# A change to a kernel

A Trainium2 kernel in raw Bass. Each change is traced through the code before it is run; then its result is given, and at the end why.

## The inputs

From the reference program:

~~~python
kernel_name = 'mk_adj_preln_d2_adj_r2_e2e5a5'
~~~

The reference program's inputs, by name, type and shape:

~~~text
x: float32 [32, 256, 128]
adj: float32 [256, 256]
L0_gnn_W1: float32 [128, 128]
L0_gnn_b1: float32 [128]
L0_gnn_W2: float32 [128, 128]
L0_gnn_b2: float32 [128]
L1_gnn_Wg0: float32 [128, 128]
L1_gnn_bg0: float32 [128]
L1_gnn_Wg1: float32 [128, 128]
L1_gnn_bg1: float32 [128]
L1_gnn_Wih: float32 [4, 512, 128]
L1_gnn_Whh: float32 [4, 512, 128]
L1_gnn_bih: float32 [4, 512]
L1_gnn_bhh: float32 [4, 512]
~~~

## The kernel

This version passes the check below. Parts that the changes do not touch are left out, as marked.

~~~python
from contextlib import ExitStack
import concourse.bass as bass
from concourse import mybir
F32 = mybir.dt.float32
BF16 = mybir.dt.bfloat16
ALU = mybir.AluOpType
ACT = mybir.ActivationFunctionType
AX = mybir.AxisListType
# ... lines 9 to 14 stand in the diff
N_SKIP = 4
GATE = {"i": 0, "f": 1, "g": 2, "o": 3}
def gnn_kernel(nc, x, adj, W1, b1, W2, b2, Wg0, bg0, Wg1, bg1, Wih, Whh, bih, bhh, out):
    BATCH, N, D = x.shape
    NB = N // P
    K = N - 1
    WIDE_STEPS = P - 1
# ... lines 22 to 48 left out
    with ExitStack() as ctx:
        def sb(name, shape, dt=F32):
            return ctx.enter_context(nc.sbuf_tensor(name, shape, dt))
        def sem(name):
            return ctx.enter_context(nc.semaphore(name))
        bank = [ctx.enter_context(nc.psum_tensor(f"bank{i}", [P, 512], F32)) for i in range(8)]
        ident = sb("ident", [P, NB, N]); below = sb("below", [P, NB, N]); ones = sb("ones", [P, P])
# ... lines 56 to 62 left out
        O = sb("O", [P, NB, BATCH, D])
# ... lines 64 to 70 left out
        rowsum_T = sb("rowsum_T", [1, N])
        stats = sb("stats", [P, NB, BATCH, 6]); mv = sb("mv", [P, NB, BATCH, 2]); rstd = sb("rstd", [P, NB, BATCH])
        stats2 = sb("stats2", [P, NB, BATCH, 6]); mv2 = sb("mv2", [P, NB, BATCH, 2]); rstd2 = sb("rstd2", [P, NB, BATCH])
# ... lines 74 to 86 stand in the diff
        o_rows = O[:].rearrange("p b a d -> p (b a d)").rearrange("p (r n) -> p r n", n=N)
        RVT, QT, Yn, IP = (o_rows[:, i:i + 2] for i in (24, 26, 28, 30))
        QTp = PmT
        dbc = sb("dbc", [P, N]); ne2 = sb("ne2", [P, N + 1])
        gl = sb("gl", [P, N]); gh = sb("gh", [P, N]); off = sb("off", [P, N]); bnd = sb("bnd", [P, 8])
        lam = sb("lam", [P, PTS]); pa = sb("pa", [P, PTS]); pm = sb("pm", [P, PTS]); pr = sb("pr", [P, PTS])
# ... lines 93 to 98 stand in the diff
        mid = o_rows[:, 15:18].rearrange("p r (i w) -> p (r i) w", w=PTS)
        cnt = sb("cnt", [P, LANES]); lo = sb("lo", [P, LANES]); junk3 = sb("junk3", [P, LANES, 64]); lamj = sb("lamj", [P, 2])
        dl4, q4, r4, gam, delta, aa, bb, zl, zr = (o_rows[:, i:j] for i, j in (
            (0, 4), (4, 8), (8, 12), (12, 14), (14, 16), (16, 18), (18, 20), (20, 22), (22, 24)))
        gmin = sb("gmin", [P, 2]); z = sb("z", [P, 2, N]); ssq = sb("ssq", [P, 2]); zn = sb("zn", [P, 2]); rn = sb("rn", [P, 2])
        nn4 = o_rows[:, 12:16]
        SEGS = 4 * (N // CH)
        uv = o_rows[:, 16:25].rearrange("p r n -> p (r n)")[:, 0:SEGS * 2 * (CH + 2)].rearrange("p (c e i) -> p c e i", e=2, i=CH + 2)
# ... lines 107 to 114 left out
        nbs = drow
        Zk, U, UT = Gs, A, V
# ... lines 117 to 124 left out
        HT = O[:].rearrange("p b a d -> p (b a d)").rearrange("p (a n) -> p a n", n=N)
        h_rows = H[:].rearrange("p b a d -> p (b a d)").rearrange("p (r n) -> p r n", n=N)
        gates = h_rows[:, 0:4 * SLOTS].rearrange("p (q g) n -> p q g n", g=4)
# ... lines 128 to 137 stand in the diff
            third_rdy gate_ps gate_act cell_rdy tanh_rdy h_rdy ig_rdy tr_ps out_add out_dma""".split()}
        block = ctx.enter_context(nc.Block())
        def halves(t):
# ... lines 141 to 184 left out
        def _(pool):
            g = nc.gpsimd
            for t, val in ((ident, 0.0), (ones, 1.0), (below, 1.0)):
                g.memset(t[:], val).then_inc(S["consts"], 1)
            pool.wait_ge(S["consts"], 3)
            g.affine_select(out=ident[:], in_=ident[:], compare_op=ALU.not_equal, fill=1.0, base=0,
# ... lines 191 to 197 stand in the diff
            for i, o in enumerate((0, ROWS)):
                pool.wait_ge(S["consts"], 11 + 2 * i)
                g.iota(grid[o:o + ROWS], pattern=[[1, WIDTH[0]]], base=0, channel_multiplier=WIDTH[0], allow_small_or_imprecise_dtypes=True).then_inc(S["consts"], 1)
                pool.wait_ge(S["consts"], 12 + 2 * i)
                g.iota(tau_col[o:o + ROWS], pattern=[[2 * ROWS, LANES]], base=1 - N, channel_multiplier=2, allow_small_or_imprecise_dtypes=True).then_inc(S["consts"], 1)
            pool.wait_ge(S["consts"], 15)
            for o in range(2):
                for i in range(2):
# ... lines 206 to 239 stand in the diff
                elif i == 1:
                    pool.wait_ge(act, 2)
                    g.affine_select(out=Pm[:], in_=Gs[:], compare_op=ALU.is_gt, fill=0.0, base=0,
                                    pattern=[[-P, NB], [1, N]], channel_multiplier=-1).then_inc(me, 1)
                elif i == 2:
                    pool.wait_ge(act, 4)
                    g.tensor_tensor(RT[:], ident[:], PmT[:], ALU.subtract).then_inc(me, 1)
                    g.tensor_tensor(MT[:], ident[:], PmT[:], ALU.add).then_inc(me, 1)
                elif i < 17 and i % 2 == 1:
                    r = (i - 3) // 2
                    pool.wait_ge(act, 5 + 3 * r)
                    g.tensor_tensor(IP[:], ident[:], Pm[:], ALU.add).then_inc(me, 1)
                elif i == 18:
                    pool.wait_ge(act, 27)
                    g.tensor_tensor(Yn[:], Yn[:], ident[:], ALU.add).then_inc(me, 1)
                    pool.wait_ge(me, 12)
                    g.tensor_tensor(Yn[:], Yn[:], ident[:], ALU.add).then_inc(me, 1)
                elif i == 21:
                    pool.wait_ge(act, 30)
                    g.tensor_tensor(QTp[:].rearrange("p b (r i) -> p b i r", r=2), QT[:].rearrange("p b (i r) -> p b i r", r=2),
                                    ident[:].rearrange("p b (i r) -> p b i r", r=2), ALU.add).then_inc(me, 1)
# ... lines 261 to 265 left out
            for gr in range(SETS):
                pool.wait_ge(S["h_rdy"], UNITS.index((gr, (2, 1, None), SLOTS - 1)) + 1)
                rows = slice(2 * SLOTS * gr, 2 * SLOTS * (gr + 1))
# ... lines 269 to 273 left out
        def _(act):
            a = nc.scalar.activation
            act.wait_ge(S["adjT_rdy"], 1)
            for j in range(NB):
                a(adjT[:, j].rearrange("p (r b i) -> p b i r", r=2, b=NB), bank[6][:, j * N:(j + 1) * N].rearrange("p (b i r) -> p b i r", b=NB, r=2),
                  ACT.Copy).then_inc(S["adjT_cp"], 1)
            act.wait_ge(S["deg_rdy"], 1)
# ... lines 281 to 297 stand in the diff
                if 1 <= i <= 21:
                    act.wait_ge(S["wy_pe"], i)
# ... lines 300 to 303 left out
                elif 3 <= i <= 16:
                    if i % 2 == 1:
                        act.wait_ge(S["wy_pool"], 4 + (i - 3) // 2)
# ... lines 307 to 319 left out
            for s in range(SWEEPS):
                w = WIDTH[s]
                for c in range(NCH):
                    u = s * NCH + c
                    for h in range(2):
                        act.wait_ge(S["poly_half"], 2 * u + h + 1)
                        if u:
                            act.wait_ge(S["chg_ready"], 2 * u + h - 1)
                        o = 8 * h
                        a(sgn[:, o + 1:o + 9, 0:w], poly[:, o + 2:o + 10, 0:w], ACT.Sign).then_inc(S["sgn_ready"], 1)
                    act.wait_ge(S["chg_ready"], 2 * u + 1)
                    if c + 1 < NCH:
                        a(sgn[:, 0, 0:w], poly[:, CH + 1, 0:w], ACT.Sign).then_inc(S["sgn_carry"], 1)
                    else:
                        a(sgn[:, 0], unit_row, ACT.Sign).then_inc(S["sgn_carry"], 1)
                    if 1 <= u <= 21:
                        wy(u)
                    if 22 <= u < 24:
                        for q in range(4):
                            act.wait_ge(S["wlt_ps"], 4 * (u - 22) + q + 1)
                            a(WlT[:, u - 22, q], bank[4 + q % 2][:].rearrange("p (g d) -> p g d", g=4), ACT.Copy).then_inc(S["wlt_cp"], 1)
                act.wait_ge(S["ends_ps"], s + 1)
                a(down[:, :, 0:w], bank[6][:, 0:2 * w].rearrange("p (i w) -> p i w", w=w), ACT.Copy).then_inc(S["down_cp"], 1)
            for c in range(PAIRS + 1):
# ... lines 344 to 348 left out
                if c >= 1:
                    e = c - 1
                    act.wait_ge(S["hw_ps"], e + 1)
                    a(H[:, :, 2 * e:2 * e + 2].rearrange("p b a d -> p a b d"), bank[4 + e % 2][:].rearrange("p (a b d) -> p a b d", a=2, b=NB),
                      ACT.Copy).then_inc(S["hw_cp"], 1)
            act.wait_ge(S["z_norm"], 1)
            a(zn[:], ssq[:], ACT.Sqrt).then_inc(S["z_root"], 1)
            act.wait_ge(S["zt_ps"], 1)
            a(Zk[:], halves(bank[1][:]), ACT.Copy).then_inc(S["zt_cp"], 1)
            act.wait_ge(S["u_ps"], 1)
            a(U[:], halves(bank[2][:]), ACT.Copy).then_inc(S["u_cp"], 1)
            act.wait_ge(S["u_ps"], 2)
            a(UT[:], halves(bank[3][:]), ACT.Copy).then_inc(S["u_cp"], 1)
            for c in range(PAIRS + 5):
                if c < PAIRS:
# ... lines 364 to 366 left out
                    a(hid[:, c % 2], bank[c % 2][:], ACT.Relu, bias=bias_col[:, 0:1]).then_inc(S["l0_hids"], 1)
                if c >= 4 and c % 2 == 0 and (c - 4) // 2 < GROUPS:
                    gr = (c - 4) // 2
                    act.wait_ge(S["ln2_stats"], gr + 1)
                    a(rstd2[:, :, 4 * gr:4 * gr + 4], mv2[:, :, 4 * gr:4 * gr + 4, 1], ACT.Sqrt).then_inc(S["ln2_root"], 1)
# ... lines 372 to 376 left out
            for c in range(PAIRS):
                act.wait_ge(S["l1_agg"], c + 1)
                a(aggs[:, c % 2], bank[c % 2][:], ACT.Copy).then_inc(S["l1_aggs"], 1)
                act.wait_ge(S["l1_ys"], c + 1)
                a(H[:, :, 2 * c:2 * c + 2], H[:, :, 2 * c:2 * c + 2], ACT.Relu).then_inc(S["l1_y"], 1)
            for c in range(PAIRS):
                act.wait_ge(S["l1_agg2"], c + 1)
                a(aggs[:, c % 2], bank[4 + c % 2][:], ACT.Copy).then_inc(S["l1_agg2s"], 1)
# ... lines 385 to 406 left out
        def _(pe):
            mm = nc.tensor.matmul
            idf = ident[:, 0, 0:P]
# ... lines 410 to 414 left out
            def tr256(dst, src):
                for b in range(NB):
                    for j in range(NB):
                        last = nc.tensor.transpose(bank[dst][:, j * N + b * P:j * N + (b + 1) * P], src[:, b, j * P:(j + 1) * P], idf)
                return last
            pe.wait_ge(S["adj_in"], 16)
            pe.wait_ge(S["consts"], 5)
            for b in range(NB):
                for j in range(NB):
                    last = nc.tensor.transpose(bank[6][:, j * N + b * P:j * N + (b + 1) * P], adj_sb[:, b, j::NB], idf)
            last.then_inc(S["adjT_rdy"], 1)
            for j in range(NB):
                for b in range(NB):
                    last = mm(bank[0][:, j:j + 1], adj_sb[:, b, j * P:(j + 1) * P], ones[:, 0:1], start=(b == 0), stop=(b == 1))
            last.then_inc(S["colsum"], 1)
            pe.wait_ge(S["diag_rdy"], 1)
            for b in range(NB):
                last = mm(bank[1][:, 0:N], ones[:], tmp[:, b, :], start=(b == 0), stop=(b == 1))
# ... lines 433 to 459 stand in the diff
                    pe.wait_ge(pool, 1)
                    mm256(1, Vh, Vh)
# ... lines 462 to 491 left out
            for s in range(SWEEPS):
                w = WIDTH[s]
                for c in range(NCH):
# ... lines 495 to 507 left out
                    if c == 0 and s:
                        pe.wait_ge(S["sweep_used"], s)
                    for h in range(2):
                        pe.wait_ge(S["chg_ready"], 2 * u + h + 1)
# ... lines 512 to 514 left out
                        last.then_inc(S["sweep_ps"], 1)
                pe.wait_ge(S["ends_in"], s + 1)
                for o in range(2):
                    last = mm(bank[6 + o][:, 0:2 * w], sel[:, o].rearrange("p a r -> p (a r)"), poly[:, 0:2, 0:w], start=True, stop=True)
                last.then_inc(S["ends_ps"], 1)
                if s == 0:
                    pe.wait_ge(S["loc_in"], 1)
# ... lines 522 to 524 left out
                    last.then_inc(S["loc_ps"], 1)
            pe.wait_ge(S["ln_norm"], NB * BATCH)
            pe.wait_ge(S["wy_act"], 30)
# ... lines 528 to 547 left out
            pe.wait_ge(S["down_cp"], SWEEPS)
# ... lines 549 to 555 left out
            mm(bank[5][:, N:2 * N], bg1row[:], rowsum_T[:], start=True, stop=True).then_inc(S["bgm_ps"], 1)
# ... lines 557 to 562 left out
            pe.wait_ge(S["wy_pool"], 14)
# ... lines 564 to 610 left out
            for c in range(PAIRS + 1):
# ... lines 612 to 616 left out
                if c >= 1:
# ... lines 618 to 621 left out
                    mm(bank[6 + e % 2][:], Wg1s[:], aggs[:, e % 2], start=True, stop=True).then_inc(S["l1_z_ps"], 1)
# ... lines 623 to 657 left out
        def _(dve):
            v = nc.vector
            n_link = [0]
            def link(ins):
                n_link[0] += 1
                ins.then_inc(S["dve_link"], 1)
                dve.wait_ge(S["dve_link"], n_link[0])
# ... lines 665 to 667 left out
            tt, ts, stt = v.tensor_tensor, v.tensor_scalar, v.scalar_tensor_tensor
            dve.wait_ge(S["adj_in"], 16)
            dve.wait_ge(S["consts"], 5)
            link(v.tensor_reduce(rs[:], adj_sb[:], AX.X, ALU.add))
            link(tt(tmp[:], adj_sb[:], ident[:], ALU.mult))
            link(v.tensor_reduce(dg[:], tmp[:], AX.X, ALU.add))
            link(tt(rs[:], rs[:], dg[:], ALU.subtract))
# ... lines 675 to 678 left out
            ts(deg[:], deg[:], TINY, None, ALU.max).then_inc(S["deg_rdy"], 1)
            dve.wait_ge(S["root0"], 1)
            link(v.reciprocal(dinv[:], sq[:]))
            link(tt(dinv[:], dinv[:], pos[:], ALU.mult))
            for b in range(NB):
                ins = ts(tmp[:, b], ident[:, b], dinv[:, b:b + 1], None, ALU.mult)
# ... lines 685 to 690 stand in the diff
            ins.then_inc(S["lap_rdy"], 1)
            dve.wait_ge(S["lt_rdy"], 1)
# ... lines 693 to 700 stand in the diff
                if n < 0:
                    return
                if n == 0:
                    dve.wait_ge(S["x_in"], 32)
                if n < 64:
                    v.bn_stats(stats[:, b, i, :], X[:, b, i, :])
                elif n < 128:
                    ins = v.bn_aggr(mv[:, b, i, :], stats[:, b, i, :])
                    if n == 127:
                        link(ins)
                        ts(mv[:, :, :, 1], mv[:, :, :, 1], EPS, None, ALU.add).then_inc(S["ln_stats"], 1)
                elif n == 134:
                    dve.wait_ge(S["ln_root"], 1)
                    v.reciprocal(stats[:, :, :, 0], rstd[:]).then_inc(S["ln_rstd"], 1)
                elif 140 <= n < 204:
                    b, i = divmod(n - 140, BATCH)
# ... lines 717 to 804 stand in the diff
            link(tt(gl[:, 1:N], gl[:, 1:N], off[:, 0:N - 1], ALU.subtract))
            link(v.tensor_reduce(bnd[:, 0:1], gh[:], AX.X, ALU.max))
            link(v.tensor_reduce(bnd[:, 1:2], gl[:], AX.X, ALU.min))
            link(tt(bnd[:, 2:3], bnd[:, 0:1], bnd[:, 1:2], ALU.subtract))
            link(ts(bnd[:, 2:3], bnd[:, 2:3], 1e-6, None, ALU.max))
            link(ts(bnd[:, 2:3], bnd[:, 2:3], 1.0 / SPAN, None, ALU.mult))
            link(v.reciprocal(bnd[:, 7:8], bnd[:, 2:3]))
# ... lines 812 to 814 left out
            link(stt(out=bnd[:, 5:6], in0=bnd[:, 1:2], scalar=-1.0, in1=bnd[:, 0:1], op0=ALU.mult, op1=ALU.max))
            link(ts(bnd[:, 5:6], bnd[:, 5:6], bnd[:, 7:8], 8 * 2.0 ** -24, ALU.mult, ALU.mult))
            v.tensor_copy(dbh[0:ROWS], dbc[0:ROWS, 0:STEPS])
            v.tensor_copy(dbh[ROWS:P], dbc[ROWS:P, N - 1:N - 1 - STEPS:-1])
            v.tensor_copy(neh[0:ROWS], ne2[0:ROWS, 0:STEPS])
            link(v.tensor_copy(neh[ROWS:P], ne2[ROWS:P, N:N - STEPS:-1]))
# ... lines 821 to 823 left out
            def changes(n, w):
                dve.wait_ge(S["sgn_ready"], n + 1)
                if n % 2 == 0 and n:
                    dve.wait_ge(S["sgn_carry"], n // 2)
                if n >= 2:
                    dve.wait_ge(S["sweep_ps"], n - 1)
                o = 8 * (n % 2)
                tt(chg[:, o:o + 8, 0:w], sgn[:, o + 1:o + 9, 0:w], sgn[:, o:o + 8, 0:w], ALU.mult).then_inc(S["chg_ready"], 1)
            for s in range(SWEEPS):
# ... lines 833 to 835 left out
                else:
# ... lines 837 to 841 left out
                    dve.wait_ge(S["sgn_ready"], 2 * s * NCH)
                v.memset(poly[:, 0], 0.0)
                link(v.memset(poly[:, 1], 1.0))
                for c in range(NCH):
                    u = s * NCH + c
                    for i in range(CH):
                        k = CH * c + i
                        if u and i % 8 == 0:
                            dve.wait_ge(S["sgn_ready"], 2 * u - 1 + i // 8)
                        if u and i == 8:
                            dve.wait_ge(S["sgn_carry"], u)
# ... lines 853 to 858 left out
                        else:
                            ins.then_inc(S["poly_half"], 1)
                            dve.wait_ge(S["poly_half"], 2 * u + i // 8 + 1)
# ... lines 862 to 873 left out
                ins.then_inc(S["ends_in"], 1)
                changes(2 * (s + 1) * NCH - 1, w)
                dve.wait_ge(S["down_cp"], s + 1)
# ... lines 877 to 887 left out
                dve.wait_ge(S["sweep_ps"], 2 * (s + 1) * NCH)
                v.tensor_reduce(shift_sum[:, 0:w], bank[0][:].rearrange("p (g i) -> p i g", i=w), AX.X, ALU.add).then_inc(S["sweep_used"], 1)
                dve.wait_ge(S["sweep_used"], s + 1)
                link(tt(shift_sum[:, 0:w], shift_sum[:, 0:w], m3, ALU.add))
                if s == 0:
# ... lines 893 to 896 left out
                    tt(ind0, ind0, ind1, ALU.subtract).then_inc(S["loc_in"], 1)
                    dve.wait_ge(S["loc_ps"], 1)
                    for j in range(LANES):
                        link(ts(junk3[:, j], bank[7][:, j * P:j * P + w], tau_col[:, j:j + 1], None, ALU.is_lt, ALU.add, accum_out=cnt[:, j:j + 1]))
                        link(tt(cnt[:, j:j + 1], cnt[:, j:j + 1], bank[7][:, j * P + w:j * P + w + 1], ALU.mult))
                        link(stt(out=cnt[:, j:j + 1], in0=bank[7][:, j * P + w + 1:j * P + w + 2], scalar=float(w), in1=cnt[:, j:j + 1], op0=ALU.mult, op1=ALU.add))
                else:
                    for j in range(LANES):
                        link(ts(junk3[:, j, 0:f], shift_sum[:, j * f:(j + 1) * f], tau_col[:, j:j + 1], None, ALU.is_lt, ALU.add, accum_out=cnt[:, j:j + 1]))
                link(ts(cnt[:], cnt[:], -1.0, 0.0, ALU.add, ALU.max))
                base = bnd[:, 3:4].to_broadcast([P, LANES]) if s == 0 else lo[:]
                link(stt(out=lo[:], in0=cnt[:], scalar=step, in1=base, op0=ALU.mult, op1=ALU.add))
            half_step = bnd[:, 6:7]
            link(ts(half_step, step, 0.5, None, ALU.mult))
            for o in range(2):
                rows = slice(o * ROWS, (o + 1) * ROWS)
                ins = ts(lamj[rows, :], lo[rows, o:LANES:2], bnd[rows, 6:7], bnd[rows, 2:3], ALU.add, ALU.mult)
            link(ins)
            inv = bnd[:, 7:8]
# ... lines 916 to 922 stand in the diff
            dve.wait_ge(S["wy_pe"], 21)
            for e in range(2):
# ... lines 925 to 928 left out
            def wide(m, i):
                return m[:, :, i:i + 1].to_broadcast([P, SEGS, 2])
# ... lines 931 to 1054 left out
            for c in range(1, PAIRS + 2):
                if c <= PAIRS:
                    e = c - 1
                    dve.wait_ge(S["l0_o"], e + 1)
                    tt(O[:, :, 2 * e:2 * e + 2, :], bank[4 + e % 2][:].rearrange("p (a b d) -> p b a d", a=2, b=NB),
                       b2bc[:].unsqueeze(1).unsqueeze(1).to_broadcast([P, NB, 2, D]), ALU.add).then_inc(S["l0_os"], 1)
# ... lines 1061 to 1079 left out
            for e in range(PAIRS):
                dve.wait_ge(S["l1_y_ps"], e + 1)
                tt(H[:, :, 2 * e:2 * e + 2, :], bank[2 + e % 2][:].rearrange("p (a b d) -> p b a d", a=2, b=NB),
                   bg0m[:].unsqueeze(2).to_broadcast([P, NB, 2, D]), ALU.add).then_inc(S["l1_ys"], 1)
            for e in range(PAIRS):
                dve.wait_ge(S["l1_z_ps"], e + 1)
                tt(HT[:, 2 * e:2 * e + 2, :], bank[6 + e % 2][:].rearrange("p (a n) -> p a n", a=2),
                   bg1m[:].unsqueeze(1).to_broadcast([P, 2, N]), ALU.add).then_inc(S["l1_zs"], 1)
            def hidden(w):
# ... lines 1089 to 1099 left out
                elif t == p - 1:
                    dst = window(c, p, t, part)
                    a2 = 1 if part is not None else 2
                    tt(dst, og.rearrange("p (a w) -> p a w", a=a2), th.rearrange("p (a w) -> p a w", a=a2), ALU.mult).then_inc(S["h_rdy"], 1)
# ... lines 1104 to 1146 left out
~~~

## The check

Each version is built for the chip and then run in the instruction-level simulator with its race detector on. The run must end, and the outputs must be finite and agree with the reference within bounds. A version can fail by a data race, a semaphore race, a deadlock, NaN or inf, wrong values, a read of memory that it has not written, or a refusal by the build. The simulator fills memory that was never written with NaN and refuses most reads of bytes that still belong to an earlier tile.

## Change 1, to the kernel above

~~~diff
--- before.py
+++ after.py
@@ -9,6 +9,7 @@
 P = 128
 TINY = 1e-30
 E2_MIN = 1e-20
+SEED = 1e-15
 BIG = 1e15
 MINOR_MIN = 1e-25
 EPS = 1e-5
@@ -74,13 +75,12 @@
         A = sb("A", [P, NB, N]); V = sb("V", [P, NB, N]); tmp = sb("tmp", [P, NB, N])
         deg = sb("deg", [P, 2]); rs = sb("rs", [P, 2]); dg = sb("dg", [P, 2]); dinv = sb("dinv", [P, 2]); pos = sb("pos", [P, 2])
         drow = sb("drow", [P, N]); sq = sb("sq", [P, 2])
-        xcol = sb("xcol", [P, NB, 1]); root = sb("root", [P, 1]); half = sb("half", [P, 1])
-        negbeta = sb("negbeta", [P, N]); cc = sb("cc", [P, N]); g1 = sb("g1", [P, 1])
-        vrow2 = sb("vrow2", [P, 2, N]); urow = sb("urow", [P, N]); junk = sb("junk", [P, N]); junk2 = sb("junk2", [P, 3, N])
-        dot = sb("dot", [P, 1]); ncv = sb("ncv", [P, 2]); y = sb("y", [P, 2]); pcol = sb("pcol", [P, 2, 1])
-        alpha = sb("alpha", [P, 1]); sigma = sb("sigma", [P, 1]); t0 = sb("t0", [P, 2, 1]); t1 = sb("t1", [P, 2, 1])
-        ncp = sb("ncp", [P, 2]); ncvm = sb("ncvm", [P, 2]); pm1 = sb("pm1", [P, 2]); pvc = sb("pvc", [P, 2])
-        sigt = sb("sigt", [P, 1]); vt = sb("vt", [P, 2, 1])
+        root = sb("root", [P, 1]); absx = sb("absx", [P, 1]); sgm = sb("sgm", [P, 1]); half = sb("half", [P, 1])
+        NG = sb("NG", [P, N, 2]); RC = sb("RC", [P, N, 2]); sh = sb("sh", [P, N])
+        vrow2 = sb("vrow2", [P, 2, N]); junk2 = sb("junk2", [P, 2, N])
+        y = sb("y", [P, 2]); ym = sb("ym", [P, 2]); tm = sb("tm", [P, 2]); npc = sb("npc", [P, 2])
+        xm = sb("xm", [P, 2]); cx = sb("cx", [P, 2]); cV = sb("cV", [P, 2]); ccV = sb("ccV", [P, 2]); cnp = sb("cnp", [P, 2]); zc = sb("zc", [P, 2])
+        gq = sb("gq", [P, 1]); w1 = sb("w1", [P, 1]); pv = sb("pv", [P, 1]); vt = sb("vt", [P, 2])
         Vh = sb("Vh", [P, NB, N]); VT = sb("VT", [P, NB, N]); sc = sb("sc", [P, N])
         Gs = sb("Gs", [P, NB, N]); Pm = sb("Pm", [P, NB, N]); PmT = sb("PmT", [P, NB, N])
         RT = sb("RT", [P, NB, N]); MT = sb("MT", [P, NB, N]); Rm = sb("Rm", [P, NB, N])
@@ -93,6 +93,7 @@
         sgn = sb("sgn", [P, CH + 1, PTS], BF16); chg = sb("chg", [P, CH, PTS], BF16)
         unit_row = ones[:, 0:PTS]
         shift_sum = sb("shift_sum", [P, PTS + 1])
+        R = o_rows[:, 18:24].rearrange("p r n -> p (r n)").rearrange("p (b k j) -> p b k j", b=NB, j=3)
         poly = o_rows[:, 0:9].rearrange("p r (i w) -> p (r i) w", w=PTS)
         ind0, ind1 = (o_rows[:, i:i + 2].rearrange("p r n -> p (r n)") for i in (10, 12))
         down = o_rows[:, 14:15].rearrange("p r (i w) -> p (r i) w", w=PTS)
@@ -128,10 +129,10 @@
         cell, hst, ig, tc = (h_rows[:, (4 + i) * SLOTS:(5 + i) * SLOTS] for i in range(4))
         S = {n: sem(n) for n in """x_in adj_in w_in b_in lw_in consts dve_link colsum deg_rdy root0 diag_rdy drow_rdy lap_rdy
             lt_rdy adjT_rdy adjT_cp wlt_ps wlt_cp biases
-            x_ready xrow_act xrow_dve sigma_ready root_ready vrow_ready half_ready beta_ready g1_ready c_ready y_ready
-            p_ready vel_ready half_upd t1_ready t0_ready low_upd y01_ready y0_ready sigt_ready pool_link ncv_ready pm_ready pvc_ready ncp_ready prow_ready dot_ready u_ready upd
+            x_ready xrow_dve xrow_act sig_ready root_ready abs_ready sgm_ready g1_ready vrow_ready y_part y01_ready y_done half_ready pb_ready np_ready c_ready
+            xm_ready vt_ready v_ready cv_ready ccv_ready cnp_ready ym_ready t_ready a00_ready sy_ready nprow_ready cx_ready gq_ready w1_ready pv_ready z_ready a_half low_upd upd s_hist d0_ready seed_rdy half_upd
             ln_stats ln_root ln_rstd ln_norm
-            wy_act wy_pool wy_pe d_rows d_rdy poly_half sgn_ready chg_ready sweep_ps sweep_used ends_in ends_ps down_cp loc_in loc_ps sgn_carry
+            wy_act wy_pool wy_pe poly_half sgn_ready chg_ready sweep_ps sweep_used ends_in ends_ps down_cp loc_in loc_ps sgn_carry
             z_norm z_root z_signed zt_ps zt_cp u_ps u_cp
             hT_ps hT_cp hw_ps hw_cp l0_agg l0_hids l1_y_ps l1_z_ps l0_o l0_os l0_y l0_x ln2_stats ln2_root ln2_norm ln2_relu
             l1_agg l1_aggs l1_y l1_ys l1_agg2 l1_agg2s l1_z l1_zs bgm_ps
@@ -191,7 +192,7 @@
                             pattern=[[P, NB], [-1, N]], channel_multiplier=1).then_inc(S["consts"], 1)
             g.affine_select(out=below[:], in_=below[:], compare_op=ALU.is_gt, fill=0.0, base=0,
                             pattern=[[P, NB], [-1, N]], channel_multiplier=1).then_inc(S["consts"], 1)
-            for t, val in ((negbeta, 0.0), (cc, 1.0), (V, 0.0), (sgn, 1.0)):
+            for t, val in ((NG, 0.0), (RC, 1.0), (V, 0.0), (sgn, 1.0)):
                 g.memset(t[:], val).then_inc(S["consts"], 1)
             g.iota(fine[:], pattern=[[1, FINE]], base=0, channel_multiplier=0, allow_small_or_imprecise_dtypes=True).then_inc(S["consts"], 1)
             g.iota(tau_row[:], pattern=[[2 * ROWS, LANES], [0, 2], [2, ROWS]], base=1 - N, channel_multiplier=0, allow_small_or_imprecise_dtypes=True).then_inc(S["consts"], 1)
@@ -206,34 +207,35 @@
                     g.tensor_copy(sel[:, o, i], ident[:, 0, o * ROWS:(o + 1) * ROWS]).then_inc(S["consts"], 1)
             pool.wait_ge(S["consts"], 19)
             g.tensor_tensor(fold[:], sel[:, 0], sel[:, 1], ALU.add).then_inc(S["consts"], 1)
+            g.tensor_copy(R[:, :, 0:K, 1], ident[:, :, 1:N]).then_inc(S["consts"], 1)
+            g.tensor_scalar(R[:, :, 0:K, 2], ident[:, :, 1:N], 2.0, None, ALU.mult).then_inc(S["consts"], 1)
             for k in range(K):
                 c0 = k + 1
                 b0 = 0 if k < P - 1 else 1
-                nb, c, vrow = negbeta[:, k:k + 1], cc[:, k:k + 1], vrow2[:, k % 2]
-                if k:
-                    pool.wait_ge(S["upd"], k)
-                else:
-                    pool.wait_ge(S["half_upd"], 1)
-                if k + 1 < K:
-                    g.tensor_tensor(t0[:, b0:2], A[:, b0:2, c0:c0 + 1], below[:, b0:2, c0:c0 + 1], ALU.mult).then_inc(S["t0_ready"], 1)
-                pool.wait_ge(S["sigma_ready"], k + 1)
-                g.tensor_scalar(sigt[:], sigma[:], TINY, None, ALU.max).then_inc(S["sigt_ready"], 1)
-                pool.wait_ge(S["beta_ready"], k + 1)
-                g.tensor_scalar(vt[:, b0:2], ident[:, b0:2, c0:c0 + 1], nb, None, ALU.mult).then_inc(S["pool_link"], 1)
-                pool.wait_ge(S["pool_link"], 2 * k + 1)
-                g.tensor_tensor(V[:, b0:2, k:k + 1], vt[:, b0:2], xcol[:, b0:2], ALU.add).then_inc(S["pool_link"], 1)
-                pool.wait_ge(S["p_ready"], k + 1)
-                g.tensor_tensor(pm1[:, b0:2], pcol[:, b0:2, 0], below[:, b0:2, c0], ALU.mult).then_inc(S["pm_ready"], 1)
-                pool.wait_ge(S["pm_ready"], k + 1)
-                pool.wait_ge(S["vel_ready"], k + 1)
-                pool.wait_ge(S["c_ready"], k + 1)
-                g.tensor_scalar(pvc[:, b0:2], pm1[:, b0:2], vrow[:, c0:c0 + 1], c, ALU.mult, ALU.mult).then_inc(S["pvc_ready"], 1)
-                pool.wait_ge(S["pvc_ready"], k + 1)
-                g.tensor_tensor(t1[:, b0:2, 0], t0[:, b0:2, 0], pvc[:, b0:2], ALU.subtract).then_inc(S["t1_ready"], 1)
+                w = 2 - b0
+                pb, c = NG[:, k, 0:1].to_broadcast([P, w]), RC[:, k, 1:2].to_broadcast([P, w])
+                x, bs = R[:, b0:2, k, 0], slice(b0, 2)
+                last = k + 1 == K
+                pool.wait_ge(S["x_ready"], k + 1)
+                if not last:
+                    g.tensor_tensor(xm[:, bs], x, below[:, bs, c0], ALU.mult).then_inc(S["xm_ready"], 1)
+                pool.wait_ge(S["pb_ready"], k + 1)
+                g.tensor_tensor(vt[:, bs], ident[:, bs, c0], pb, ALU.mult).then_inc(S["vt_ready"], 1)
+                pool.wait_ge(S["vt_ready"], k + 1)
+                g.tensor_tensor(V[:, bs, k], x, vt[:, bs], ALU.subtract).then_inc(S["v_ready"], 1)
+                if not last:
+                    pool.wait_ge(S["c_ready"], k + 1)
+                    pool.wait_ge(S["v_ready"], k + 1)
+                    g.tensor_tensor(cV[:, bs], V[:, bs, k], c, ALU.mult).then_inc(S["cv_ready"], 1)
+                    pool.wait_ge(S["cv_ready"], k + 1)
+                    g.tensor_tensor(ccV[:, bs], cV[:, bs], c, ALU.mult).then_inc(S["ccv_ready"], 1)
+                    pool.wait_ge(S["np_ready"], k + 1)
+                    g.tensor_tensor(cnp[:, bs], npc[:, bs], c, ALU.mult).then_inc(S["cnp_ready"], 1)
             def wy(i):
                 act, me = S["wy_act"], S["wy_pool"]
                 if i == 0:
                     pool.wait_ge(act, 1)
+                    pool.wait_ge(S["v_ready"], K)
                     for b in range(NB):
                         ins = g.tensor_tensor(Vh[:, b], V[:, b], sc[:], ALU.mult)
                     ins.then_inc(me, 1)
@@ -281,17 +283,38 @@
             a(sq[:], deg[:], ACT.Sqrt).then_inc(S["root0"], 1)
             for k in range(K):
                 c0 = k + 1
+                bl = (0, 1) if k < P - 1 else (1,)
                 vrow = vrow2[:, k % 2]
-                act.wait_ge(S["xrow_act"], k + 1)
-                a(junk[:, c0:N], bank[3][:, c0:N], ACT.Square, accum_out=sigma[:]).then_inc(S["sigma_ready"], 1)
-                act.wait_ge(S["sigma_ready"], k + 1)
-                a(root[:], sigma[:], ACT.Sqrt).then_inc(S["root_ready"], 1)
-                a(vrow[:, c0:N], bank[3][:, c0:N], ACT.Copy).then_inc(S["vrow_ready"], 1)
+                last = k + 1 == K
+                act.wait_ge(S["sig_ready"], k + 1)
+                a(root[:], bank[0][:, 0:1], ACT.Sqrt, scale=4.0).then_inc(S["root_ready"], 1)
+                a(absx[:], bank[0][:, 1:2], ACT.Abs, scale=0.5).then_inc(S["abs_ready"], 1)
+                a(sgm[:], bank[0][:, 0:1], ACT.Copy).then_inc(S["sgm_ready"], 1)
+                act.wait_ge(S["root_ready"], k + 1)
+                act.wait_ge(S["abs_ready"], k + 1)
+                act.wait_ge(S["sgm_ready"], k + 1)
+                a(NG[:, k, 1:2], absx[:], ACT.Identity, scale=root[:], bias=sgm[:]).then_inc(S["g1_ready"], 1)
+                if not last:
+                    act.wait_ge(S["xrow_act"], k + 1)
+                    a(vrow[:, c0 + 1:N], bank[3][:, c0 + 1:N], ACT.Copy).then_inc(S["vrow_ready"], 1)
+                    act.wait_ge(S["y_done"], k + 1)
+                    for b in bl:
+                        ins = a(ym[:, b:b + 1], y[:, b:b + 1], ACT.Identity, scale=below[:, b, c0:c0 + 1])
+                    ins.then_inc(S["ym_ready"], 1)
+                    act.wait_ge(S["ym_ready"], k + 1)
+                    act.wait_ge(S["c_ready"], k + 1)
+                    for b in bl:
+                        ins = a(tm[:, b:b + 1], ym[:, b:b + 1], ACT.Identity, scale=RC[:, k, 0:1], bias=tmp[:, b, c0 + 1:c0 + 2])
+                    ins.then_inc(S["t_ready"], 1)
+                    act.wait_ge(S["pv_ready"], k + 1)
+                else:
+                    act.wait_ge(S["sy_ready"], k + 1)
+                a(sh[:, k:k + 1], bank[7][:, 0:1], ACT.Copy).then_inc(S["s_hist"], 1)
                 if k == P + 64:
                     act.wait_ge(S["ln_stats"], 1)
                     a(rstd[:], mv[:, :, :, 1], ACT.Sqrt).then_inc(S["ln_root"], 1)
             act.wait_ge(S["c_ready"], K)
-            a(sc[:], cc[:], ACT.Sqrt).then_inc(S["wy_act"], 1)
+            a(sc[:], RC[:, :, 1], ACT.Sqrt).then_inc(S["wy_act"], 1)
             def evac(dst, src, scale=1.0):
                 a(dst[:], halves(bank[src][:]), ACT.Copy, scale=scale).then_inc(S["wy_act"], 1)
             def wy(i):
@@ -433,27 +456,45 @@
             last.then_inc(S["drow_rdy"], 1)
             pe.wait_ge(S["lap_rdy"], 1)
             tr256(2, A).then_inc(S["lt_rdy"], 1)
+            pe.wait_ge(S["half_upd"], 1)
+            pe.wait_ge(S["consts"], 22)
+            mm(bank[2][:, 0:1], ident[:, 0, 0:1].to_broadcast([P, P]), A[:, 0, 0:1], start=True, stop=True).then_inc(S["d0_ready"], 1)
             for k in range(K):
+                c0 = k + 1
                 bl = (0, 1) if k < P - 1 else (1,)
+                last = k + 1 == K
                 pe.wait_ge(S["x_ready"], k + 1)
-                to = ((3, "xrow_act"), (4, "xrow_dve"))
-                for dst, s_ in (to[::-1] if k < WIDE_STEPS else to):
+                for b in bl:
+                    ins = nc.tensor.transpose(bank[4][:, b * P:(b + 1) * P], R[:, b, k, 0:1].to_broadcast([P, P]), idf)
+                ins.then_inc(S["xrow_dve"], 1)
+                for b in bl:
+                    ins = mm(bank[0][:, 0:2], R[:, b, k, 0:1].to_broadcast([P, P]), R[:, b, k, 0:2], start=(b == bl[0]), stop=(b == 1))
+                ins.then_inc(S["sig_ready"], 1)
+                if not last:
+                    if k:
+                        pe.wait_ge(S["vrow_ready"], k)
                     for b in bl:
-                        last = nc.tensor.transpose(bank[dst][:, b * P:(b + 1) * P], xcol[:, b, :].to_broadcast([P, P]), idf)
-                    last.then_inc(S[s_], 1)
+                        ins = nc.tensor.transpose(bank[3][:, b * P:(b + 1) * P], R[:, b, k, 0:1].to_broadcast([P, P]), idf)
+                    ins.then_inc(S["xrow_act"], 1)
                 if k < P - 1:
                     if k:
                         pe.wait_ge(S["low_upd"], k)
-                    mm(bank[6][:, 0:1], A[:, 1, 0:P], xcol[:, 1, :], start=True, stop=True).then_inc(S["y01_ready"], 1)
-                pe.wait_ge(S["p_ready"], k + 1)
+                    mm(bank[6][:, 0:1], A[:, 1, 0:P], R[:, 1, k, 0:1], start=True, stop=True).then_inc(S["y01_ready"], 1)
+                if not last:
+                    if k:
+                        pe.wait_ge(S["upd"], k)
+                    mm(bank[1][:, 0:1], ident[:, c0 // P, c0:c0 + 1].to_broadcast([P, P]), A[:, c0 // P, c0:c0 + 1], start=True, stop=True).then_inc(S["a00_ready"], 1)
+                pe.wait_ge(S["y_done"], k + 1)
+                if k:
+                    pe.wait_ge(S["s_hist"], k)
                 for b in bl:
-                    last = nc.tensor.transpose(bank[5][:, b * P:(b + 1) * P], pcol[:, b, :].to_broadcast([P, P]), idf)
-                last.then_inc(S["prow_ready"], 1)
-            pe.wait_ge(S["consts"], 20)
-            pe.wait_ge(S["d_rows"], 1)
-            for b in range(NB):
-                last = mm(bank[5][:, 0:N], ones[:], tmp[:, b, :], start=(b == 0), stop=(b == 1))
-            last.then_inc(S["d_rdy"], 1)
+                    ins = mm(bank[7][:, 0:3], y[:, b:b + 1].to_broadcast([P, P]), R[:, b, k, :], start=(b == bl[0]), stop=(b == 1))
+                ins.then_inc(S["sy_ready"], 1)
+                if not last:
+                    pe.wait_ge(S["np_ready"], k + 1)
+                    for b in bl:
+                        ins = nc.tensor.transpose(bank[5][:, b * P:(b + 1) * P], npc[:, b:b + 1].to_broadcast([P, P]), idf)
+                    ins.then_inc(S["nprow_ready"], 1)
             def wy(i):
                 act, pool, me = S["wy_act"], S["wy_pool"], S["wy_pe"]
                 if i == 1:
@@ -685,6 +726,7 @@
             ins.then_inc(S["diag_rdy"], 1)
             dve.wait_ge(S["drow_rdy"], 1)
             link(v.tensor_copy(drow[:], bank[1][:, 0:N]))
+            ts(tmp[:], ident[:], SEED, None, ALU.mult).then_inc(S["seed_rdy"], 1)
             for b in range(NB):
                 link(stt(out=A[:, b], in0=ident[:, b], scalar=rs[:, b:b + 1], in1=adj_sb[:, b], op0=ALU.mult, op1=ALU.subtract))
                 ins = stt(out=A[:, b], in0=A[:, b], scalar=dinv[:, b:b + 1], in1=drow[:], op0=ALU.mult, op1=ALU.mult)
@@ -693,8 +735,9 @@
             link(tt(A[:], A[:], halves(bank[2][:]), ALU.add))
             ts(A[:], A[:], 0.5, None, ALU.mult).then_inc(S["half_upd"], 1)
             dve.wait_ge(S["half_upd"], 1)
-            dve.wait_ge(S["consts"], 20)
+            dve.wait_ge(S["consts"], 22)
             NORM_AT = P
+            halves_done = [0]
             def norm1(k, h):
                 n = 2 * (k - NORM_AT) + h
                 b, i = divmod(n % (NB * BATCH), BATCH)
@@ -717,88 +760,93 @@
                     if n == 140:
                         dve.wait_ge(S["ln_rstd"], 1)
                     ts(H[:, b, i], X[:, b, i], mv[:, b, i, 0:1], stats[:, b, i, 0:1], ALU.subtract, ALU.mult).then_inc(S["ln_norm"], 1)
-            tt(xcol[:], A[:, :, 0:1], below[:, :, 0:1], ALU.mult).then_inc(S["x_ready"], 1)
+            link(tt(R[:, :, 0, 0], A[:, :, 0], below[:, :, 0], ALU.mult))
+            dve.wait_ge(S["seed_rdy"], 1)
+            tt(R[:, :, 0, 0], R[:, :, 0, 0], tmp[:, :, 1], ALU.add).then_inc(S["x_ready"], 1)
             for k in range(K):
                 c0 = k + 1
                 b0 = 0 if k < P - 1 else 1
-                bl = range(b0, 2)
-                xr = bank[4]
-                nb, c, vrow = negbeta[:, k:k + 1], cc[:, k:k + 1], vrow2[:, k % 2]
-                norm1(k, 0)
+                bl, bs, w = range(b0, 2), slice(b0, 2), 2 - b0
+                last = k + 1 == K
+                xr, vrow = bank[4], vrow2[:, k % 2]
+                pb, prn, c = NG[:, k, 0:1], RC[:, k, 0:1], RC[:, k, 1:2]
                 dve.wait_ge(S["xrow_dve"], k + 1)
-                ts(half[:], xr[:, c0:c0 + 1], 0.0, 0.5, ALU.is_ge, ALU.subtract).then_inc(S["half_ready"], 1)
                 if k:
                     dve.wait_ge(S["upd"], k)
                 for b in bl:
                     e = P if b == 0 else N
                     ins = v.tensor_tensor_reduce(out=junk2[:, b, c0:e], in0=A[:, b, c0:e], in1=xr[:, c0:e], scale=1.0, scalar=0.0,
                                                  op0=ALU.mult, op1=ALU.add, accum_out=y[:, b:b + 1])
-                    ins.then_inc(S["y_ready"], 1)
-                    if b == (1 if k < WIDE_STEPS else b0):
-                        dve.wait_ge(S["root_ready"], k + 1)
-                        dve.wait_ge(S["half_ready"], k + 1)
-                        ts(nb, root[:], half[:], 2.0, ALU.mult, ALU.mult).then_inc(S["beta_ready"], 1)
+                    if b0 == 0:
+                        ins.then_inc(S["y_part"], 1)
+                if b0 == 1:
+                    ins.then_inc(S["y_done"], 1)
+                ts(half[:], xr[:, c0:c0 + 1], 0.0, 0.5, ALU.is_lt, ALU.subtract).then_inc(S["half_ready"], 1)
                 if b0 == 0:
-                    dve.wait_ge(S["y_ready"], 2 * k + 1)
                     dve.wait_ge(S["y01_ready"], k + 1)
-                    stt(out=y[:, 0:1], in0=bank[6][:, 0:1], scalar=below[:, 0, k:k + 1], in1=y[:, 0:1], op0=ALU.mult, op1=ALU.add).then_inc(S["y0_ready"], 1)
-                dve.wait_ge(S["beta_ready"], k + 1)
-                if b0 == 0:
-                    dve.wait_ge(S["sigt_ready"], k + 1)
-                    stt(out=g1[:], in0=xr[:, c0:c0 + 1], scalar=nb, in1=sigt[:], op0=ALU.mult, op1=ALU.add).then_inc(S["g1_ready"], 1)
-                    dve.wait_ge(S["y0_ready"], k + 1)
-                dve.wait_ge(S["y_ready"], k + 1 + min(k + 1, P - 1))
-                stt(out=pcol[:, b0:2, :], in0=A[:, b0:2, c0:c0 + 1], scalar=nb, in1=y[:, b0:2].unsqueeze(2), op0=ALU.mult, op1=ALU.add).then_inc(S["p_ready"], 1)
-                if b0 == 1:
-                    dve.wait_ge(S["sigt_ready"], k + 1)
-                    stt(out=g1[:], in0=xr[:, c0:c0 + 1], scalar=nb, in1=sigt[:], op0=ALU.mult, op1=ALU.add).then_inc(S["g1_ready"], 1)
+                    dve.wait_ge(S["y_part"], 2 * (k + 1))
+                    stt(out=y[:, 0:1], in0=bank[6][:, 0:1], scalar=below[:, 0, k:k + 1], in1=y[:, 0:1], op0=ALU.mult, op1=ALU.add).then_inc(S["y_done"], 1)
+                norm1(k, 0)
+                dve.wait_ge(S["root_ready"], k + 1)
+                dve.wait_ge(S["half_ready"], k + 1)
+                tt(pb, root[:], half[:], ALU.mult).then_inc(S["pb_ready"], 1)
+                dve.wait_ge(S["pb_ready"], k + 1)
+                dve.wait_ge(S["y_done"], k + 1)
+                if not last:
+                    stt(out=npc[:, bs], in0=A[:, bs, c0], scalar=pb, in1=y[:, bs], op0=ALU.mult, op1=ALU.subtract).then_inc(S["np_ready"], 1)
                 dve.wait_ge(S["g1_ready"], k + 1)
-                v.reciprocal(c, g1[:]).then_inc(S["c_ready"], 1)
+                v.reciprocal(RC[:, k, :], NG[:, k, :]).then_inc(S["c_ready"], 1)
+                if last:
+                    break
+                dve.wait_ge(S["xm_ready"], k + 1)
+                dve.wait_ge(S["c_ready"], k + 1)
+                tt(cx[:, bs], xm[:, bs], c.to_broadcast([P, w]), ALU.mult).then_inc(S["cx_ready"], 1)
+                dve.wait_ge(S["sy_ready"], k + 1)
+                ts(gq[:], bank[7][:, 0:1], prn, bank[7][:, 1:2], ALU.mult, ALU.subtract).then_inc(S["gq_ready"], 1)
+                dve.wait_ge(S["a00_ready"], k + 1)
+                ts(w1[:], bank[1][:, 0:1], pb, bank[7][:, 2:3], ALU.mult, ALU.subtract).then_inc(S["w1_ready"], 1)
+                dve.wait_ge(S["t_ready"], k + 1)
+                dve.wait_ge(S["cx_ready"], k + 1)
+                dve.wait_ge(S["gq_ready"], k + 1)
+                stt(out=R[:, bs, k + 1, 0], in0=cx[:, bs], scalar=gq[:], in1=tm[:, bs], op0=ALU.mult, op1=ALU.subtract, reverse1=True).then_inc(S["x_ready"], 1)
+                dve.wait_ge(S["w1_ready"], k + 1)
+                ts(pv[:], w1[:], pb, bank[7][:, 0:1], ALU.mult, ALU.add).then_inc(S["pv_ready"], 1)
+                norm1(k, 1)
+                todo = [b for b in reversed(bl) if c0 + 1 < (P if b == 0 else N)]
+                dve.wait_ge(S["cv_ready"], k + 1)
+                dve.wait_ge(S["nprow_ready"], k + 1)
+                for b in todo:
+                    e = P if b == 0 else N
+                    stt(out=A[:, b, c0 + 1:e], in0=bank[5][:, c0 + 1:e], scalar=cV[:, b:b + 1], in1=A[:, b, c0 + 1:e], op0=ALU.mult, op1=ALU.add).then_inc(S["a_half"], 1)
+                    halves_done[0] += 1
+                dve.wait_ge(S["ccv_ready"], k + 1)
+                dve.wait_ge(S["cnp_ready"], k + 1)
+                dve.wait_ge(S["pv_ready"], k + 1)
+                stt(out=zc[:, bs], in0=ccV[:, bs], scalar=pv[:], in1=cnp[:, bs], op0=ALU.mult, op1=ALU.add).then_inc(S["z_ready"], 1)
                 dve.wait_ge(S["vrow_ready"], k + 1)
-                tt(vrow[:, c0:c0 + 1], vrow[:, c0:c0 + 1], nb, ALU.add).then_inc(S["vel_ready"], 1)
-                norm1(k, 1)
-                dve.wait_ge(S["c_ready"], k + 1)
-                ts(ncp[:, b0:2], pcol[:, b0:2, 0], c, -1.0, ALU.mult, ALU.mult).then_inc(S["ncp_ready"], 1)
-                dve.wait_ge(S["pool_link"], 2 * k + 2)
-                ts(ncv[:, b0:2], V[:, b0:2, k], c, -1.0, ALU.mult, ALU.mult).then_inc(S["ncv_ready"], 1)
-                dve.wait_ge(S["vel_ready"], k + 1)
-                if b0 == 0:
-                    dve.wait_ge(S["ncp_ready"], k + 1)
-                    dve.wait_ge(S["t0_ready"], k + 1)
-                    stt(out=A[:, 1, c0:N], in0=vrow[:, c0:N], scalar=ncp[:, 1:2], in1=A[:, 1, c0:N], op0=ALU.mult, op1=ALU.add).then_inc(S["half_upd"], 1)
-                dve.wait_ge(S["prow_ready"], k + 1)
-                v.tensor_tensor_reduce(out=junk2[:, 2, c0:N], in0=bank[5][:, c0:N], in1=vrow[:, c0:N], scale=c, scalar=0.0,
-                                       op0=ALU.mult, op1=ALU.add, accum_out=dot[:]).then_inc(S["dot_ready"], 1)
-                dve.wait_ge(S["ncv_ready"], 2 * k + 1)
-                tt(ncvm[:, b0:2], ncv[:, b0:2], below[:, b0:2, c0], ALU.mult).then_inc(S["ncv_ready"], 1)
-                dve.wait_ge(S["dot_ready"], k + 1)
-                stt(out=urow[:, c0:N], in0=vrow[:, c0:N], scalar=dot[:], in1=bank[5][:, c0:N], op0=ALU.mult, op1=ALU.subtract, reverse1=True).then_inc(S["u_ready"], 1)
-                dve.wait_ge(S["u_ready"], k + 1)
-                dve.wait_ge(S["ncv_ready"], 2 * k + 2)
-                dve.wait_ge(S["t1_ready"], k + 1)
-                if k + 1 < K:
-                    stt(out=xcol[:, b0:2, 0], in0=ncvm[:, b0:2], scalar=urow[:, c0:c0 + 1], in1=t1[:, b0:2, 0], op0=ALU.mult, op1=ALU.add).then_inc(S["x_ready"], 1)
-                dve.wait_ge(S["ncp_ready"], k + 1)
-                for b in ((0,) if b0 == 0 else (1,)):
+                dve.wait_ge(S["z_ready"], k + 1)
+                dve.wait_ge(S["a_half"], halves_done[0])
+                for b in todo:
                     e = P if b == 0 else N
-                    stt(out=A[:, b, c0:e], in0=vrow[:, c0:e], scalar=ncp[:, b:b + 1], in1=A[:, b, c0:e], op0=ALU.mult, op1=ALU.add).then_inc(S["half_upd"], 1)
-                for b in reversed(bl):
-                    e = P if b == 0 else N
-                    dve.wait_ge(S["half_upd"], k + 3 + min(k, P - 1) - b if b0 == 0 else k + 1 + P)
-                    ins = stt(out=A[:, b, c0:e], in0=urow[:, c0:e], scalar=ncv[:, b:b + 1], in1=A[:, b, c0:e], op0=ALU.mult, op1=ALU.add)
-                    if b0 == 0 and b == 1:
+                    ins = stt(out=A[:, b, c0 + 1:e], in0=vrow[:, c0 + 1:e], scalar=zc[:, b:b + 1], in1=A[:, b, c0 + 1:e], op0=ALU.mult, op1=ALU.add)
+                    if b == 1 and len(todo) == 2:
                         ins.then_inc(S["low_upd"], 1)
+                if len(todo) == 1 and b0 == 0:
+                    ins.then_inc(S["low_upd"], 1)
+                    dve.wait_ge(S["low_upd"], k + 1)
+                    ins = v.memset(zc[:, 0:1], 0.0)
                 ins.then_inc(S["upd"], 1)
-                if b0 == 0:
-                    dve.wait_ge(S["low_upd"], k + 1)
-            dve.wait_ge(S["upd"], K)
-            tt(tmp[:], A[:], ident[:], ALU.mult).then_inc(S["d_rows"], 1)
-            stt(out=ne2[:, 1:N + 1], in0=negbeta[:], scalar=-1.0, in1=negbeta[:], op0=ALU.mult, op1=ALU.mult)
+            dve.wait_ge(S["c_ready"], K)
+            dve.wait_ge(S["s_hist"], K)
+            dve.wait_ge(S["d0_ready"], 1)
+            pbs, rnb2 = NG[:, :, 0], junk2[:, 0]
+            v.tensor_copy(dbc[:, 0:1], bank[2][:, 0:1])
+            tt(rnb2, RC[:, :, 0], RC[:, :, 0], ALU.mult)
+            stt(out=ne2[:, 1:N + 1], in0=pbs, scalar=-1.0, in1=pbs, op0=ALU.mult, op1=ALU.mult)
             v.memset(ne2[:, 0:1], 0.0)
-            link(stt(out=off[:], in0=negbeta[:], scalar=-1.0, in1=negbeta[:], op0=ALU.mult, op1=ALU.max))
+            link(stt(out=off[:], in0=pbs, scalar=-1.0, in1=pbs, op0=ALU.mult, op1=ALU.max))
+            link(tt(dbc[:, 1:N], sh[:, 0:K], rnb2[:, 0:K], ALU.mult))
             link(ts(ne2[:, 1:N], ne2[:, 1:N], -E2_MIN, None, ALU.min))
-            dve.wait_ge(S["d_rdy"], 1)
-            link(v.tensor_copy(dbc[:], bank[5][:, 0:N]))
             link(tt(gh[:], dbc[:], off[:], ALU.add))
             link(tt(gl[:], dbc[:], off[:], ALU.subtract))
             link(tt(gh[:, 1:N], gh[:, 1:N], off[:, 0:N - 1], ALU.add))
@@ -916,7 +964,7 @@
             for j in range(2):
                 ts(dl4[:, j], dbc[:], lamj[:, j:j + 1], inv, ALU.subtract, ALU.mult)
                 ts(dl4[:, 2 + j], dbc[:, ::-1], lamj[:, j:j + 1], inv, ALU.subtract, ALU.mult)
-            link(ts(nbs[:], negbeta[:], inv, None, ALU.mult))
+            link(ts(nbs[:], NG[:, :, 0], inv, -1.0, ALU.mult, ALU.mult))
             for j in range(2):
                 ts(nn4[:, j], ne2[:, 0:N], inv, inv, ALU.mult, ALU.mult)
                 ts(nn4[:, 2 + j], ne2[:, N:0:-1], inv, inv, ALU.mult, ALU.mult)
~~~

### Trace

**Step 1. Hunks in order.**
- Constants: `SEED = 1e-15`.
- Buffers: the xcol/negbeta/cc/urow/dot family goes. `NG`, `RC` [P,N,2], `sh`, `npc`, `xm`, `cx`, `cV`, `ccV`, `cnp`, `zc`, `tm`, `ym` and others come. `R` aliases `o_rows` 18:24.
- Semaphore list rewritten.
- Pool: memsets NG and RC, fills R columns 1 and 2 (consts 21, 22), new loop, `v_ready` wait in `wy(0)`.
- ACT: root, absx, sgm, g1, vrow, ym, tm, sh; `sc` from `RC[:, :, 1]`.
- PE: d0 in bank 2; loop on banks 4, 0, 3, 6, 1, 7, 5; d_rows block removed.
- DVE: seed in `tmp`, new loop, new `dbc`; `nbs` from NG.

**Step 2. Space and alias.** The large old rows were negbeta, cc, urow, junk (1 KiB each), vrow2 2, junk2 3: 9 KiB. The new ones are NG 2, RC 2, sh 1, vrow2 2, junk2 2: 9 KiB. Growth is nil. NB*BATCH = 64 and `o_rows` needs 32 rows of 256. R has 6*256 = 1536 = 2*256*3 elements, so the shape fits. Poly is rows 0:9, ind 10:14, down 14, mid 15:18, RVT to IP 24:32: none meets 18:24. Later views such as `uv`, `bb`, `zl` and `zr` do, but only after the reduction has been consumed. Whether left-out lines name a removed tensor cannot be seen.

**Step 3. Algebra.** half is -0.5 for x>=0, root is 2|x|, so pb = -sign|x| and `V = x - pb e`. absx*root + sgm = |x0||x| + sigma, so c = 2/(v'v). `npc = A[:,c0]*pb - y` = -Av. Bank 7 holds s = y'x, y0, 2*y0 because R columns 1 and 2 are e and 2e. `w1 = a00*pb - 2y0`, `pv = w1*pb + s` = v'Av. The updates add -cv(Av)' and v'*(c²pv v - cAv): correct. The next column is H y/pb = y/pb - c v (s/pb - y0), and gq is that bracket; `reverse1=True` gives tm - cx*gq. The diagonal is s/pb², matching `sh * rnb2`; d0 is A[0,0]. `nbs` multiplies by -1, restoring the old sign.

**Step 4. Does dropping column c0 from the update lose data?** Step k updates from c0+1, which is the next c0. For k=126, c0=127, todo=[1] from column 128; k=127 reads A[:,1,128:256], all current. For k=125 both blocks update column 127, read by npc at 126. At k=253 column 255 is updated; k=254 uses it. Nothing stale is used. Rows at or above k hold leftovers, but x is masked by `below`, and those rows only see a reflection-like product, so they stay bounded.

**Step 5. Initial writes.** Are R columns 1, 2 written before PE reads? Pool makes them increments 21 and 22; PE and DVE wait 22. R[...,0] at k=0 is linked, then added with `tmp[:, :, 1]` after seed_rdy. The tmp rewrite comes after `drow_rdy`, when PE has read tmp. ACT's tmp bias reaches column c0+1 = 255 at most and follows x_ready. R[:,0,127,0] is written at k=126; later only block 1 is used. RC entry 255 is 1.0 and NG entry 255 is 0.

**Step 6. Counts.** y_part gets two per k for k<127, waited as 2(k+1). y_done gets one per k in either branch. low_upd: k=0..125 from the b=1 update; at k=126 the single-todo branch adds it, then the memset carries upd. PE waits low_upd up to 126. upd: 254 increments, DVE waits 254 at k=254. a_half is compared with the running host count. s_hist reaches 255, with PE waiting at most 254 before k=254. vrow_ready and xrow_act both skip the last trip. v_ready reaches 255, matching `wy(0)`.

**Step 7. Deadlock, first trip.** DVE gives x_ready 1. PE does rows, sigma, y01, a00. DVE makes y_done, ACT root, DVE pb and np, ACT g1, DVE c. Pool makes xm before pb and then v, cV, ccV, cnp. PE makes sy and nprow. ACT makes vrow, ym, t. DVE then gives x_ready 2, pv, and ACT reads bank 7. DVE waits cv, nprow, z, vrow, all available. No circle. On the last trip ACT waits sy_ready, not pv_ready, and DVE breaks after c_ready.

**Step 8. PSUM banks.** The Trainium skill's PSUM page says two engines on one bank and quadrant collide, reads included. Bank 7 is read by DVE (gq, w1, pv) and ACT (sh): ACT waits `pv_ready`. PE rewrites it after y_done and s_hist k. Bank 0 is read by ACT only, and its next write needs x_ready, behind t_ready. Bank 4 is read only by DVE before x_ready. Bank 3 waits vrow_ready k. Bank 5: PE waits np_ready k+1, behind DVE's upd k. Bank 1: PE waits upd k, after w1. Bank 6: the DVE read precedes y_done. Bank 2's late read by DVE faces PE's wy work, but PE runs wy from u>=1 behind chg_ready, which DVE issues later.

**Step 9. SBUF reuse.** ACT writes vrow at k+2 behind x_ready, after DVE waited upd. Pool overwrites cV, ccV and cnp only after the next c_ready, behind upd. xm is rewritten after x_ready, whose instruction waited cx_ready. npc: PE's read is covered by nprow and Pool's by cnp. y: PE by sy_ready, ACT by t_ready. PE's y01 read of A[:,1] is covered by y01_ready, and a00 by a00_ready. Pool may still read R[...,k,0] for V when DVE writes R[...,k+1,0]: the boxes interleave but the elements are disjoint. NG[:,k,0] and NG[:,k,1] are likewise separate words.

**Step 10. Operands.** `ts(gq, bank[7], prn, bank[7][:,1:2])` has one PSUM tensor input plus a PSUM pointer scalar; the PSUM page does not count pointer scalars against the one-input limit, and all are fp32. Pool touches SBUF only. The three-column matmul starts at bl[0] and stops at b=1.

**Step 11. Range.** Could ccV overflow? It scales as |x|^-3. A column at SEED alone gives about 5e44, infinite in fp32. An exactly zero column would do that. Reflections mix later columns, but an isolated node 0 or a broken-up graph could produce it. Ordinary columns, even 1e-8, give 1e24. The input values are not printed, so some risk remains.

**Step 12. LayerNorm pieces.** norm1(191,1) gives n=127 and ln_stats; ACT takes it at k=192, and DVE waits ln_root at n=134, k=195. The skipped call at k=254 has n=253, beyond 204.

**Step 13. Weighing.** No certain fault was found. The riskiest access is ACT's bank 7 read beside DVE's, closed by `act.wait_ge(S["pv_ready"], k + 1)`. Remaining risks are ccV overflow on degenerate input and unseen references to removed names. The forecast is that it passes.

Verdict before the run: it passes the check (chance of passing: 81 in 100).

### Result

The version passed the check. It also gave the right result on a Trainium2 chip.

## Why change 1 passed

A near version failed with a data race:

~~~text
RaceCondition: Single-core race (core 0)
READ(V) without proper synchronization with prior op WRITE(V) which is Pool instruction #1553, but this READ is only synchronized with Pool instructions through #1552.
Prior Instruction I-3456 :  PL TensorTensor wait:S[vt_ready]>=255 out=[dt.float32@V_set+510:[[512, 128], [256, 1]]] in=[dt.float32@O_set+6138:[[8192, 128], [768, 1]], dt.float32@vt_set+1:[[2, 128], [1, 1]]] op=AluOpType.subtract  update:S[v_ready]++1
Current Instruction I-3459 :  PL TensorTensor out=[dt.float32@Vh_set+256:[[512, 128], [1, 256]]] in=[dt.float32@V_set+256:[[512, 128], [1, 256]], dt.float32@sc_set:[[256, 128], [1, 256]]] op=AluOpType.mult  update:S[wy_pool]++1
~~~

From that version to this one:

~~~diff
--- before.py
+++ after.py
@@ -236,4 +236,5 @@
                 if i == 0:
                     pool.wait_ge(act, 1)
+                    pool.wait_ge(S["v_ready"], K)
                     for b in range(NB):
                         ins = g.tensor_tensor(Vh[:, b], V[:, b], sc[:], ALU.mult)
~~~

The easiest place to break is the last trip of Pool's loop. At k=254, `last` is true, so the block holding `pool.wait_ge(S["v_ready"], k + 1)` is skipped and nothing in the loop waits for the final write `V[:, bs, k]`.

`wy(0)` then waits `act` >= 1. That comes from `a(sc[:], RC[:, :, 1], ACT.Sqrt)`, which follows `c_ready`. The last `c_ready` depends on `pb_ready`, `y_done` and `g1_ready`, never on `v_ready`. `pool.wait_ge(S["v_ready"], K)` closes the gap: 255 increments, one per trip.

The near version lacks only that line, and its message names the pair. I-3456 writes `V_set+510` (256 + 254, block 1, column 254) with `S[vt_ready]>=255`. I-3459 reads `V_set+256` for 256 elements into Vh.

The rule is the message's: this read counted as ordered with Pool only through #1552, while the write is #1553. Program order on Pool did not suffice.

In the old kernel, Pool likely had cover from its own later waits, `pm_ready` and `pvc_ready`, after the V write. On a chip, both operands start at partition 0, so by the core map each core would read what it wrote itself. Whether the near version would go wrong there is not run.

The trace in hindsight. The forecast was right. Step 6 decided the case: it recounted `v_ready` to 255 "matching `wy(0)`". It checked the count only, and did not say that the last trip skips its own wait or that `c_ready` bypasses the V write. Step 13 named bank 7 as the riskiest access; its closing line is sound, but the near version failed on V.

Recounted: 9 KiB old and new rows, 1536 elements of R, 254 `upd`, 127 `low_upd`, n=127 at k=191, 5e44 for a seed-only column.

Step 8's bank 2 ordering rests partly on left-out PE lines, and step 2 leaves removed names unseen; the pass settles both for the build and the simulator. Step 11's overflow did not occur on the tested inputs; an exactly zero column is not run.

To carry over. When a rewritten loop skips a block on its last trip, list the waits inside that block and check that each last-trip write, here Pool's V column, is still waited for before its first later reader, even on the same engine.
